# A change to a kernel

A Trainium2 kernel in raw Bass. Each change is traced through the code before it is run; then its result is given, and at the end why.

## The inputs

From the reference program:

~~~python
kernel_name = 'mk_gnn_ffn_d2_gnn_r8_84a425'
~~~

The reference program's inputs, by name, type and shape:

~~~text
x: float32 [12500, 256]
src: int32 [200000]
dst: int32 [200000]
edge_weight: float32 [200000]
L0_gnn_W: float32 [256, 256]
L0_gnn_b: float32 [256]
L0_ffn_gate_w: float32 [256, 8]
L0_ffn_gate_b: float32 [8]
L0_ffn_w1: float32 [8, 256, 1024]
L0_ffn_b1: float32 [8, 1024]
L0_ffn_w2: float32 [8, 1024, 256]
L0_ffn_b2: float32 [8, 256]
L1_gnn_W: float32 [256, 256]
L1_gnn_bias: float32 [256]
L1_gnn_gamma: float32 [256]
L1_gnn_beta: float32 [256]
L1_ffn_W_gat: float32 [256, 16]
L1_ffn_att_src: float32 [4, 4]
L1_ffn_att_dst: float32 [4, 4]
L1_ffn_b_gat: float32 [16]
L1_ffn_ln_gamma: float32 [16]
L1_ffn_ln_beta: float32 [16]
L1_ffn_W1: float32 [4, 256, 512]
L1_ffn_b1: float32 [4, 512]
L1_ffn_W2: float32 [4, 512, 256]
L1_ffn_b2: float32 [4, 256]
L1_ffn_edge_index: int32 [2, 131072]
~~~

## The kernel

This version passes the check below. Parts that the changes do not touch are left out, as marked.

~~~python
import concourse.bass as bass
from concourse import mybir
from contextlib import ExitStack
from collections import namedtuple
F32, I32, BF16, U16 = mybir.dt.float32, mybir.dt.int32, mybir.dt.bfloat16, mybir.dt.uint16
ALU, ACT, AX = mybir.AluOpType, mybir.ActivationFunctionType, mybir.AxisListType
P = 128
N, D = 12500, 256
TILES = -(-N // P)
NPAD = TILES * P
BUCKETS = TILES + 1
GROUP = 7
GROUPS = TILES // GROUP
# ... lines 14 to 17 left out
ECH = -(-(-(-EDGES // P)) // LANES) * LANES
GCH = GEDGES // P
EROWS = -(-ECH // P) * P
EPAIRS = -(-(-(-EDGES // P) + TILES) // LANES) * LANES
GPAIRS = -(-(GCH + TILES) // LANES) * LANES
EBLK, GBLK = -(-EPAIRS // P), -(-GPAIRS // P)
EXPERTS, CAP, HID = 8, -(-5 * N // (4 * 8)), 1024
SLOTS = 2048
GEXP, GHID, HEADS = 4, 512, 4
# ... lines 27 to 39 left out
    def ps(self, name, shape, dt=F32):
        return self.ctx.enter_context(self.nc.psum_tensor(f"{name}_{self.nc.next_id()}", shape, dt))
    def sem(self, name):
        s = self.nc.alloc_semaphore(f"{name}_{self.nc.next_id()}")
        self.sems.append(s)
        return s
# ... lines 46 to 54 left out
    def __init__(self, eng, sem, base=0, once=None):
        self.eng, self.sem, self.base, self.n, self.once = eng, sem, base, 0, once
# ... lines 57 to 73 left out
def bc(ap, n, axis=2):
    a = ap.unsqueeze(axis)
    shape = list(a.shape)
    shape[axis] = n
    return a.to_broadcast(shape)
def constants(nc, k):
    with Stage(nc) as s, nc.Block() as block:
        done = s.sem("constants_done")
        @block.gpsimd
        def _(pool):
# ... lines 84 to 100 left out
            nc.gpsimd.memset(k.zero[:, :], 0.0).then_inc(done, 1)
def layer_norm_in(nc, k, x, agg, table):
    xv = x.rearrange("(g j p) d -> g p j d", j=GROUP, p=P)
    tv = table[0:NPAD, :].rearrange("(g j p) d -> g p j d", j=GROUP, p=P)
    with Stage(nc) as s:
# ... lines 106 to 112 left out
        loaded = [s.sem(f"loaded{g}") for g in range(GROUPS)]
        stored = [s.sem(f"stored{h}") for h in range(2)]
        var_done, std_done, normed, chain, turned, copied, multiplied, made, zeros, offset = (s.sem(n) for n in (
            "var_done", "std_done", "normed", "chain", "turned", "copied", "multiplied", "made", "zeros", "offset"))
        rows = lambda g: slice(g * GROUP, (g + 1) * GROUP)
        with nc.Block() as block:
            @block.sync
# ... lines 120 to 126 stand in the diff
                sp.wait_ge(zeros, 16)
                for h in range(2):
                    sp.wait_ge(stored[h], GROUPS // 2 * 16)
            @block.vector
            def _(dve):
                link = Chain(dve, chain)
                link(nc.vector.memset(agg[:, TILES, :], 0.0))
                def moments(g):
                    dve.wait_ge(loaded[g], 16)
                    for j in range(GROUP):
                        link(nc.vector.bn_stats(stats[:, j, :], agg[:, g * GROUP + j, :]))
# ... lines 138 to 151 left out
            def _(pool):
                for g in range(GROUPS):
                    pool.wait_ge(normed, (g + 1) * GROUP)
                    nc.gpsimd.tensor_tensor(agg[:, rows(g), :], agg[:, rows(g), :], bc(k.b0[:, :], GROUP, 1), ALU.add).then_inc(offset, 1)
            @block.tensor
            def _(pe):
# ... lines 158 to 165 left out
                for t in range(TILES):
# ... lines 167 to 173 left out
                    ins.then_inc(multiplied, 1)
            @block.scalar
            def _(act):
# ... lines 177 to 179 left out
                def turn(t):
                    act.wait_ge(turned, t + 1)
                    if t >= 2:
                        act.wait_ge(multiplied, t - 1)
# ... lines 184 to 187 left out
                for t in range(TILES):
# ... lines 189 to 193 left out
                    act.wait_ge(multiplied, t + 1)
# ... lines 195 to 197 left out
class Planner:
    def __init__(self, s, parts, per, sums=None):
        B = BUCKETS
# ... lines 201 to 205 left out
        self.first, self.pairs, self.begin, self.rel, self.drel, self.sel = (
            s.sb(n, [P, B], F32) for n in ("first", "pairs", "begin", "rel", "drel", "sel"))
# ... lines 208 to 212 left out
def plan_store(sp, w, plan):
    sp.wait_ge(w.planned, 1)
    sp.dma_start(plan.tiles.rearrange("(b p) -> p b", p=P), w.tint[:, 0:plan.blocks], allow_slow_non_contiguous=True).then_inc(w.kept, 16)
    sp.wait_ge(w.kept, 16)
def plan_columns(nc, dve, link, k, w, plan, keys):
    B, n = BUCKETS, w.parts
    link(nc.vector.tensor_scalar(w.edge_i[0:n, :, :], keys[:, :, 0:P:P - 1], 7, None, ALU.arith_shift_right))
    link(nc.vector.tensor_copy(w.edge[0:n, :, :], w.edge_i[0:n, :, :]))
    tiles = bc(k.iota[0:n, 0:B], w.per)
    for c, (end, op) in enumerate(((1, ALU.is_lt), (0, ALU.is_le))):
        link(nc.vector.tensor_tensor(w.hit[0:n, :, :], bc(w.edge[0:n, :, end], B, 1), tiles, op))
# ... lines 224 to 226 left out
    link(nc.vector.tensor_copy(w.first[:, :], w.sums[:, 0:B]))
    link(nc.vector.tensor_tensor(w.pairs[:, :], w.sums[:, B:2 * B], w.first[:, :], ALU.subtract))
    link(nc.vector.tensor_tensor_scan(w.begin[:, :], w.pairs[:, :], w.pairs[:, :], 0.0, ALU.add, ALU.bypass))
    link(nc.vector.tensor_tensor(w.begin[:, :], w.begin[:, :], w.pairs[:, :], ALU.subtract))
    link(nc.vector.tensor_tensor(w.rel[:, :], w.first[:, :], w.begin[:, :], ALU.subtract))
    link(nc.vector.tensor_copy(w.drel[:, 0:1], w.rel[:, 0:1]))
    link(nc.vector.tensor_tensor(w.drel[:, 1:B], w.rel[:, 1:B], w.rel[:, 0:B - 1], ALU.subtract))
    m = plan.blocks
    for q in range(m):
        link(nc.vector.tensor_scalar(w.sel[:, 1:B], w.begin[:, 1:B], k.qcol[:, q:q + 1], None, ALU.is_le, ALU.add, accum_out=w.tcol[:, q:q + 1]))
        link(nc.vector.scalar_tensor_tensor(w.sel[:, :], w.begin[:, :], k.qcol[:, q:q + 1], w.drel[:, :], ALU.is_le, ALU.mult, accum_out=w.ccol[:, q:q + 1]))
    link(nc.vector.tensor_tensor(w.ccol[:, 0:m], w.ccol[:, 0:m], k.qcol[:, 0:m], ALU.add))
    link(nc.vector.tensor_scalar(plan.chunk[:, 0:m], w.ccol[:, 0:m], float(plan.chunks - 1), None, ALU.min))
# ... lines 240 to 262 stand in the diff
            @block.vector
            def _(dve):
                link = Chain(dve, chain)
                dve.wait_ge(loaded, 16)
                plan_columns(nc, dve, link, k, w, plan, raw[0:parts, :, :])
                sort_packs(nc, dve, link, k, e, ECH, packed)
E_FREE, G_FREE = 11, 10
KEY_BIAS, FIELD = 3 << 28, (1 << 14) - 1
def sort_steps(free):
    for phase in range(1, free + 8):
        yield "flip", phase
        if phase > free:
            yield "turn", phase
            for j in range(phase - 1, free - 1, -1):
# ... lines 277 to 279 left out
            yield "turn", phase
# ... lines 281 to 285 left out
class Sorter:
# ... lines 287 to 294 left out
        self.chain, self.held, self.turned = s.sem("sort_chain"), s.sem("sort_held"), s.sem("sort_turned")
        self.steps = list(sort_steps(free))
        self.links, self.swaps, self.turns = [0], [0], [0]
        for step, by in self.steps:
# ... lines 299 to 302 left out
    def phase(self, phase):
        return self.steps.index(("flip", phase)) if phase <= self.free + 7 else len(self.steps)
# ... lines 305 to 307 left out
def sort_loads(sp, w, high, low, weight, packed):
    flat = lambda v: v.rearrange("r e -> (r e)").rearrange("(p n) -> p n", p=P)
    count = high.shape[0]
    sp.dma_start(w.key[0][:, 0:count].bitcast(I32), flat(high)).then_inc(packed, 16)
    sp.dma_start(w.key[1][:, 0:count].bitcast(I32), flat(low)).then_inc(packed, 16)
    if w.weighted:
        sp.dma_start(w.pay[:, 0:count], flat(weight)).then_inc(packed, 16)
def sort_packs(nc, dve, link, k, w, count, packed):
# ... lines 316 to 331 left out
    dve.wait_ge(packed, 48 if w.weighted else 32)
# ... lines 333 to 338 left out
        step, by = w.steps[i]
# ... lines 340 to 373 left out
        step, by = w.steps[i]
# ... lines 375 to 389 left out
    def __init__(self, s, w, plan, sums=None):
        self.parts, self.width = plan.chunks * P // w.n, 3 if w.weighted else 2
        self.high, self.rec = s.sb("high", [P, w.n], I32), s.sb("rec", [P, w.n, self.width], F32)
        self.chain, self.made, self.stored = s.sem("rec_chain"), s.sem("rec_made"), s.sem("rec_stored")
        self.plan, self.columns = plan, Planner(s, self.parts, w.n // P, sums)
# ... lines 395 to 411 left out
def pack_edges(nc, k, w, high, low):
    with Stage(nc) as s, nc.Block() as block:
        packed, chain = s.sem("packed"), s.sem("chain")
        @block.sync
        def _(sp):
            sort_loads(sp, w, high, low, None, packed)
        @block.vector
        def _(dve):
            sort_packs(nc, dve, Chain(dve, chain), k, w, high.shape[0], packed)
# ... lines 421 to 425 left out
            def _(sp):
                records_stored(sp, w, r, dest)
            @block.tensor
            def _(pe):
                plan_sums(nc, pe, k, r.columns)
            @block.vector
            def _(dve):
                records_on_vector(nc, dve, k, w, r)
def pair_arrays(nc, k, plan, q, sources):
    with Stage(nc) as s:
# ... lines 436 to 441 left out
        with nc.Block() as block:
            @block.gpsimd
            def _(pool):
                for b in range(nb):
                    for n, r in enumerate(sources.rows):
                        pool.indirect_dma_start(out=got[n][:, b, :], out_offset=None, in_=r,
                                                in_offset=bass.IndirectOffsetOnAxis(ap=plan.chunk[:, b:b + 1], axis=0)).then_inc(gathered, 16)
            @block.sync
            def _(sp):
                sp.dma_start(q.tile[0:1, 0:nb * P], plan.tiles.unsqueeze(0)).then_inc(tiles, 16)
                sp.wait_ge(tiles, 16)
            @block.vector
            def _(dve):
                dve.wait_ge(gathered, 16 * nb * len(sources.rows))
                for b in range(nb):
                    if b >= 2:
                        dve.wait_ge(transposed, nf * (b - 1))
                    for f, (n, first, step) in enumerate(sources.fields):
                        src = got[n][:, b, first:first + (P - 1) * step + 1:step]
                        if f == 0:
                            ins = nc.vector.tensor_scalar(asf[:, b % 2, f, :], src, plan.shift[:, b:b + 1], None, ALU.subtract)
# ... lines 463 to 467 left out
                        nc.vector.tensor_copy(dest[:, b * P:(b + 1) * P], turned[b % 2][:, f, :]).then_inc(copied, 1)
            @block.tensor
            def _(pe):
                for b in range(nb):
                    if b >= 2:
                        pe.wait_ge(copied, nf * (b - 1))
# ... lines 474 to 480 stand in the diff
    with Stage(nc) as s:
        rows = s.sb("rows", [P, SPAN, D], F32)
        spread = s.sb("spread", [P, 2 * BANKS, P], F32)
# ... lines 484 to 491 stand in the diff
                    u = p % SPAN
                    if p >= SPAN and u % BANKS == 0:
                        pool.wait_ge(multiplied, p - SPAN + BANKS)
                    pool.indirect_dma_start(out=rows[:, u, :], out_offset=None, in_=table,
                                            in_offset=bass.IndirectOffsetOnAxis(ap=q.row[:, p:p + 1], axis=0)).then_inc(gathered[u], 16)
            @block.vector
            def _(dve):
                def spread_weights(g):
                    if g >= 2:
                        dve.wait_ge(multiplied, (g - 1) * BANKS)
                    for u in range(BANKS):
                        p = g * BANKS + u
                        nc.vector.tensor_scalar(spread[:, p % (2 * BANKS), :], k.iota[:, :], q.place[:, p:p + 1],
                                                q.weight[:, p:p + 1], ALU.is_equal, ALU.mult).then_inc(spread_done, 1)
                regs = [dve.alloc_register(f"tile{n}_{nc.next_id()}") for n in range(4)]
                def add(g):
                    for u in range(BANKS):
# ... lines 509 to 511 left out
                        dve.wait_ge(multiplied, p + 1)
                        if p:
                            dve.wait_ge(added, p)
                        sum_t = agg[:, bass.ds(tiles[u % 4], 1), :].rearrange("p o d -> p (o d)")
                        nc.vector.tensor_tensor(sum_t, sum_t, part[:, u, 0:D], ALU.add).then_inc(added, 1)
                if not begun:
                    nc.vector.memset(agg[:, :, :], 0.0).then_inc(ready, 1)
                    dve.wait_ge(ready, 1)
# ... lines 520 to 526 left out
            def _(pe):
                for p in range(EPAIRS):
                    u = p % SPAN
                    pe.wait_ge(spread_done, p + 1)
                    if p >= BANKS:
                        pe.wait_ge(added, p - BANKS + 1)
                    pe.wait_ge(gathered[u], p // SPAN * 16 + 16)
                    nc.tensor.matmul(part[:, p % BANKS, 0:D], spread[:, p % (2 * BANKS), :], rows[:, u, :], start=True, stop=True).then_inc(multiplied, 1)
                    if p % BANKS == BANKS - 1:
                        g = p // BANKS
                        for i in range(share(g), share(g + 1)):
                            if w.steps[i][0] == "turn":
                                pe.wait_ge(added, p + 1)
# ... lines 540 to 543 left out
                def _(act):
                    sort_holds(act, lambda out, src: nc.scalar.activation(out, src, ACT.Copy), w, first, last)
def turn_weights(nc, k, pairs):
    with Stage(nc) as s:
        nat = s.sb("nat", [P, 2, D], F32)
        turned = [s.ps(f"turned{n}", [P, P]) for n in range(2)]
        loaded, transposed, copied = s.sem("loaded"), s.sem("transposed"), s.sem("copied")
        with nc.Block() as block:
            @block.sync
            def _(sp):
                for n, (w, _) in enumerate(pairs):
                    if n:
                        sp.wait_ge(transposed, 4 * n)
                    sp.dma_start(nat[:, :, :], w.rearrange("(c p) i -> p c i", p=P)).then_inc(loaded, 16)
            @block.tensor
            def _(pe):
                for m in range(4 * len(pairs)):
                    c, i = m % 4 // 2, m % 2
                    pe.wait_ge(loaded, 16 * (m // 4 + 1))
                    if m >= 2:
                        pe.wait_ge(copied, m - 1)
                    nc.tensor.transpose(turned[m % 2][:, :], nat[:, c, i * P:(i + 1) * P], k.ident[:, :]).then_inc(transposed, 1)
            @block.vector
            def _(dve):
                for m in range(4 * len(pairs)):
                    c, i = m % 4 // 2, m % 2
                    dve.wait_ge(transposed, m + 1)
                    nc.vector.tensor_copy(pairs[m // 4][1][:, i, c * P:(c + 1) * P], turned[m % 2][:, :]).then_inc(copied, 1)
def load_small(nc, k, loads):
    with Stage(nc) as s, nc.Block() as block:
        loaded = s.sem("loaded")
        @block.sync
        def _(sp):
            for sbuf, dram in loads:
                sp.dma_start(sbuf, dram).then_inc(loaded, 16)
            sp.wait_ge(loaded, 16 * len(loads))
def update_nodes(nc, k, head, x_old, x_new, f_new, w, width, bias, result):
    rows = lambda v: v[0:NPAD, :].rearrange("(g j p) d -> g p j d", j=GROUP, p=P)
# ... lines 582 to 588 left out
    with Stage(nc) as s:
# ... lines 590 to 606 left out
        loaded, x_stored, f_stored, r_stored, fetched = ([s.sem(f"{n}{h}") for h in range(2)] for n in (
            "loaded", "x_stored", "f_stored", "r_stored", "fetched"))
        turns = GROUPS // 2
        with nc.Block() as block:
            @block.sync
            def _(sp):
                sp.wait_ge(go, 1)
                def turn(i, again):
                    for h in range(2):
# ... lines 616 to 618 left out
                        sp.dma_start(x[h][:, :, :], at(xo, i * 2 + h)).then_inc(loaded[h], 16)
# ... lines 620 to 639 left out
                def _(pool):
                    pool.wait_ge(go, 1)
                    def turn(i, again):
                        for h in range(2):
                            if again:
                                hold(pool, go, x_done, i * 2 + h - 1)
                            nc.gpsimd.tensor_copy(idx[:, h, :], head.rows[:, bass.ds((i * 2 + h) * GROUP, GROUP)]).then_inc(staged, 1)
                            hold(pool, go, staged, i * 2 + h + 1)
                            for j in range(GROUP):
                                pool.indirect_dma_start(out=y[h][:, j, :], out_offset=None, in_=head.table,
                                                        in_offset=bass.IndirectOffsetOnAxis(ap=idx[:, h, j:j + 1], axis=0)).then_inc(fetched[h], 16)
                    turn(0, False)
                    with pool.Fori(1, turns) as i:
                        turn(i, True)
# ... lines 654 to 679 left out
            def _(act):
# ... lines 681 to 683 left out
                def turn(i, again):
# ... lines 685 to 690 left out
                    for h in range(2):
                        act.wait_ge(var_done, i * 2 + h + 1)
                        nc.scalar.activation(std[:, :], mv[:, :, 1], ACT.Sqrt, bias=k.eps[:, :]).then_inc(std_done, 1)
                        for j in range(GROUP):
# ... lines 695 to 701 left out
                            else:
                                hold(act, go, tail_done, i * 2 * GROUP + n + 1)
                                nc.scalar.activation(result[:, bass.ds(i * 2 * GROUP + n, 1), :].rearrange("p o w -> p (o w)"),
                                                     tail_ps[n % 2][:, 0:width], ACT.Copy).then_inc(tail_used, 1)
# ... lines 706 to 757 left out
def update_first(nc, k, agg, x1, f1, logits):
    rows = lambda v: v[0:NPAD, :].rearrange("(g j p) d -> g p j d", j=GROUP, p=P)
    xv, fv = rows(x1), rows(f1)
    B = 3
    with Stage(nc) as s:
# ... lines 763 to 769 left out
        f_stored = [s.sem(f"f_stored{h}") for h in range(B)]
        var_done, std_done, normed, chain, turned, copied, multiplied, made = (s.sem(n) for n in (
            "var_done", "std_done", "normed", "chain", "turned", "copied", "multiplied", "made"))
        with nc.Block() as block:
            @block.sync
            def _(sp):
                for g in range(GROUPS):
                    sp.dma_start(xv[g, :, :, :], agg[:, g * GROUP:(g + 1) * GROUP, :]).then_inc(x_stored, 16)
                    sp.wait_ge(normed, (g + 1) * GROUP)
                    sp.dma_start(fv[g, :, :, :], f[g % B][:, :, :]).then_inc(f_stored[g % B], 16)
                sp.wait_ge(x_stored, GROUPS * 16)
                for h in range(B):
                    sp.wait_ge(f_stored[h], len(range(h, GROUPS, B)) * 16)
            @block.vector
            def _(dve):
# ... lines 785 to 791 left out
                for g in range(GROUPS):
# ... lines 793 to 796 left out
                    if g >= B:
                        dve.wait_ge(turned, (g - B + 1) * GROUP)
                        dve.wait_ge(f_stored[g % B], g // B * 16)
# ... lines 800 to 803 left out
            def _(pe):
# ... lines 805 to 812 left out
                for t in range(TILES):
# ... lines 814 to 821 left out
                    ins.then_inc(multiplied, 1)
            @block.scalar
            def _(act):
# ... lines 825 to 827 left out
                def turn(t):
                    act.wait_ge(turned, t + 1)
                    if t >= 2:
                        act.wait_ge(multiplied, t - 1)
# ... lines 832 to 835 left out
                for t in range(TILES):
# ... lines 837 to 841 left out
                    act.wait_ge(multiplied, t + 1)
                    nc.scalar.activation(logits[:, t, :], out_ps[t % 2][:, 0:EXPERTS], ACT.Copy).then_inc(made, 1)
# ... lines 844 to 852 left out
        chain, shifted, exped, hot_done, counted = (s.sem(n) for n in ("chain", "shifted", "exped", "hot_done", "counted"))
# ... lines 854 to 856 left out
            def _(act):
                act.wait_ge(shifted, 1)
                nc.scalar.activation(prob[:, :, :], prob[:, :, :], ACT.Exp).then_inc(exped, 1)
            @block.tensor
            def _(pe):
                pe.wait_ge(hot_done, 1)
                for c in range(2):
                    rhs = hot[:, c * T // 2:(c + 1) * T // 2, :].rearrange("p t e -> p (t e)")
                    nc.tensor.matmul(ranks[:, c, 0:half], k.before[:, :], rhs, start=True, stop=True)
                    nc.tensor.matmul(tots[:, c, 0:half], k.ones[:, :], rhs, start=True, stop=True).then_inc(counted, 1)
# ... lines 867 to 901 left out
def dispatch_tokens(nc, k, f, send, dest, w, first, last):
    fv = f[0:NPAD, :].rearrange("(g j p) d -> g p j d", j=GROUP, p=P)
    with Stage(nc) as s:
        rows = [s.sb(f"rows{h}", [P, GROUP, D], F32) for h in range(2)]
        idx = s.sb("idx", [P, 2, GROUP], I32)
        staged, go = s.sem("staged"), s.sem("go")
        loaded, sent = ([s.sem(f"{n}{h}") for h in range(2)] for n in ("loaded", "sent"))
        sort_ps = [s.ps(f"sort_ps{h}", [P, 512])[:, :] for h in range(2)]
        turns = GROUPS // 2
        with nc.Block() as block:
            @block.sync
            def _(sp):
                def turn(i, again):
                    for h in range(2):
                        if again:
                            hold(sp, go, sent[h], i * 16 * GROUP)
                        sp.dma_start(rows[h][:, :, :], fv[bass.ds(i * 2 + h, 1), :, :, :].rearrange("o p j d -> (o p) j d")).then_inc(loaded[h], 16)
                turn(0, False)
                with sp.Fori(1, turns) as i:
                    turn(i, True)
            @block.gpsimd
            def _(pool):
                pool.sem_inc(go, 1)
                def turn(i, again):
                    for h in range(2):
# ... lines 927 to 931 left out
                        for j in range(GROUP):
                            pool.indirect_dma_start(out=dest, out_offset=bass.IndirectOffsetOnAxis(ap=idx[:, h, j:j + 1], axis=0),
                                                    in_=rows[h][:, j, :], in_offset=None,
                                                    bounds_check=EXPERTS * SLOTS - 1, oob_is_err=False).then_inc(sent[h], 16)
# ... lines 936 to 941 left out
            def _(dve):
                sort_on_vector(nc, dve, w, first, last, sort_ps)
            @block.scalar
            def _(act):
                sort_holds(act, lambda out, src: nc.scalar.activation(out, src, ACT.Copy), w, first, last)
            @block.tensor
            def _(pe):
                for i in range(first, last):
                    if w.steps[i][0] == "turn":
                        sort_turn(nc, pe, k, w, i, sort_ps)
# ... lines 952 to 961 left out
def run_experts(nc, k, xbuf, w1, b1, w2, b2, ybuf, w, first, plan, dest):
    W, FC, BLOCKS = 512, HID // P, SLOTS // 512
# ... lines 964 to 967 left out
    last = len(w.steps)
# ... lines 969 to 1081 left out
            def _(dve):
                sort_on_vector(nc, dve, w, first, last, sort_ps)
                records_on_vector(nc, dve, k, w, r)
            @block.gpsimd
            def _(pool):
                sort_holds(pool, nc.gpsimd.tensor_copy, w, first, last)
def node_statistics(nc, k, sums, gain, offset, params):
    bias, gamma, beta = params
    turns = GROUPS // 2
    with Stage(nc) as s:
        mean, var, std, tmp = (s.sb(n, [P, D], F32) for n in ("mean", "var", "std", "tmp"))
        dev = [s.sb(f"dev{h}", [P, GROUP, D], F32) for h in range(2)]
        rows = [s.sb(f"row{n}", [P, D], F32) for n in range(3)]
        last = s.sb("last", [P, P], F32)
        sum_ps, sq_ps = s.ps("sum_ps", [P, 512]), s.ps("sq_ps", [P, 512])
        loaded, go, summed, dev_done, squared, used, chain, var_done, std_done, mask_done = (s.sem(n) for n in (
            "loaded", "go", "summed", "dev_done", "squared", "used", "chain", "var_done", "std_done", "mask_done"))
        with nc.Block() as block:
            @block.sync
            def _(sp):
                for r, v in zip(rows, params):
                    sp.dma_start(r[:, :], v.unsqueeze(0).to_broadcast([P, D])).then_inc(loaded, 16)
            @block.gpsimd
            def _(pool):
                nc.gpsimd.affine_select(out=last[:, :], in_=k.ones[:, :], compare_op=ALU.is_gt, fill=0.0,
                                        base=N - (TILES - 1) * P, pattern=[[0, P]], channel_multiplier=-1).then_inc(mask_done, 1)
# ... lines 1108 to 1129 left out
            def _(act):
                act.sem_inc(go, 1)
                with act.Fori(0, turns) as i:
                    for h in range(2):
                        act.wait_ge(dev_done, i * 2 + h + 1)
                        nc.scalar.activation(dev[h][:, :, :], dev[h][:, :, :], ACT.Square).then_inc(squared, 1)
                act.wait_ge(var_done, 1)
                nc.scalar.activation(std[:, :], var[:, :], ACT.Sqrt, bias=k.eps[:, :]).then_inc(std_done, 1)
            @block.vector
            def _(dve):
                link = Chain(dve, chain)
                dve.wait_ge(go, 1)
                dve.wait_ge(loaded, 48)
# ... lines 1143 to 1163 left out
def attention_table(nc, k, a, heads, mine, target, table):
    W = HEADS * GEXP
    with Stage(nc) as s:
# ... lines 1167 to 1169 left out
        loaded, chain, made, stored = (s.sem(n) for n in ("loaded", "chain", "made", "stored"))
        with nc.Block() as block:
            @block.sync
            def _(sp):
                for r, name in zip(att, ("L1_ffn_att_src", "L1_ffn_att_dst")):
                    sp.dma_start(r[:, :], a[name].rearrange("h e -> (h e)").unsqueeze(0).to_broadcast([P, W])).then_inc(loaded, 16)
                sp.wait_ge(made, 1)
                sp.dma_start(table.rearrange("(t p) w -> p t w", p=P), mine[:, :, :]).then_inc(stored, 16)
                sp.wait_ge(stored, 16)
            @block.vector
            def _(dve):
                link = Chain(dve, chain)
                dve.wait_ge(loaded, 32)
# ... lines 1183 to 1187 left out
                left, first = mine[:, :, W:W + HEADS], W + HEADS
# ... lines 1189 to 1196 left out
def attend_maxima(nc, k, q, table, fetched, top):
    turns = GPAIRS // LANES
    W, S = HEADS * GEXP, 3 * HEADS
    with Stage(nc) as s:
        idx = s.sb("idx", [P, LANES], I32)
        rows = s.sb("rows", [P, LANES, W + HEADS + S], F32)
# ... lines 1203 to 1211 left out
        go, staged, taken, turned, copied, away_done, listed, chain, used, drained = (s.sem(n) for n in (
            "go", "staged", "taken", "turned", "copied", "away_done", "listed", "chain", "used", "drained"))
        with nc.Block() as block:
            @block.gpsimd
            def _(pool):
                pool.wait_ge(go, 2)
                with pool.Fori(0, turns) as i:
                    for h in range(2):
                        hold(pool, go, taken, i * 2 + h + 1)
                        nc.gpsimd.tensor_copy(idx[:, h * HALF:(h + 1) * HALF], q.row[:, bass.ds(i * LANES + h * HALF, HALF)]).then_inc(staged, 1)
                        hold(pool, go, staged, i * 2 + h + 1)
                        for u in range(h * HALF, (h + 1) * HALF):
                            pool.indirect_dma_start(out=rows[:, u, :], out_offset=None, in_=table,
                                                    in_offset=bass.IndirectOffsetOnAxis(ap=idx[:, u:u + 1], axis=0)).then_inc(gathered[u], 16)
# ... lines 1226 to 1242 left out
            def _(pe):
                pe.sem_inc(listed, 2 * HALF)
                pe.wait_ge(go, 2)
                with pe.Fori(0, turns) as i:
                    for h in range(2):
# ... lines 1248 to 1251 left out
                        for v in range(HALF):
# ... lines 1253 to 1259 left out
                            nc.tensor.matmul(all_ps[u % 4][:, :, :], away[:, u, :], bc(far[:, :], HEADS, 1), start=False, stop=True).then_inc(listed, 1)
            @block.vector
            def _(dve):
# ... lines 1263 to 1288 left out
                last = turns * 2 - 1
# ... lines 1290 to 1292 left out
def attend_self(nc, k, mine, target, top, parts, sums):
    W, T = HEADS * GEXP, TILES
# ... lines 1295 to 1297 left out
        chain, shifted, exped = (s.sem(n) for n in ("chain", "shifted", "exped"))
# ... lines 1299 to 1324 left out
            def _(act):
                act.wait_ge(shifted, 1)
                nc.scalar.activation(own[:, :, :], own[:, :, :], ACT.Exp).then_inc(exped, 1)
def attend_sums(nc, k, q, fetched, parts, sums):
    count, body = GPAIRS // HALF, 4
    W = HEADS * GEXP
    with Stage(nc) as s:
# ... lines 1332 to 1339 left out
        go, hot_done, widened, turned, copied, scored, chain, shifted, exped, valued, summed, added = (s.sem(n) for n in (
# ... lines 1341 to 1351 left out
        with nc.Block() as block:
            @block.vector
            def _(dve):
# ... lines 1355 to 1361 left out
                def back(g, h):
                    tiles = load_tiles(nc, dve, q, g * HALF, regs)
                    for u in range(HALF):
# ... lines 1365 to 1367 left out
                        dve.wait_ge(added, (g + 1) * HALF + u + 1)
                        nc.vector.tensor_tensor(sum_t, sum_t, sum_ps[h % 2][:, u, 0:W + HEADS], ALU.add).then_inc(added, 1)
                def step(g, h, ahead):
# ... lines 1371 to 1390 left out
                    for j in range(HEADS):
                        nc.vector.tensor_tensor(v[:, :, j * GEXP:(j + 1) * GEXP], edges[:, :, j * GEXP:(j + 1) * GEXP],
                                                bc(v[:, :, W + j], GEXP), ALU.mult).then_inc(valued, 1)
                dve.sem_inc(added, HALF + 2)
# ... lines 1395 to 1420 left out
            def _(pe):
# ... lines 1422 to 1435 left out
                def step(g, h, ahead):
# ... lines 1437 to 1442 left out
                    pe.wait_ge(added, g * HALF + 2)
# ... lines 1444 to 1451 left out
def attention_gates(nc, k, a, sums, gate, chosen):
    W, T, E = HEADS * GEXP, TILES, GEXP
    with Stage(nc) as s:
# ... lines 1455 to 1460 left out
        loaded, chain, var_done, std_done, gap_done, exped = (s.sem(n) for n in (
            "loaded", "chain", "var_done", "std_done", "gap_done", "exped"))
        with nc.Block() as block:
            @block.sync
            def _(sp):
                for r, name in zip(row, ("L1_ffn_b_gat", "L1_ffn_ln_gamma", "L1_ffn_ln_beta")):
                    sp.dma_start(r[:, :], a[name].unsqueeze(0).to_broadcast([P, W])).then_inc(loaded, 16)
            @block.scalar
            def _(act):
                act.wait_ge(var_done, 1)
                nc.scalar.activation(var[:, :], var[:, :], ACT.Sqrt, bias=k.eps[:, :]).then_inc(std_done, 1)
                act.wait_ge(gap_done, 1)
                nc.scalar.activation(b[:, :], m2[:, :], ACT.Exp).then_inc(exped, 1)
            @block.vector
            def _(dve):
                link = Chain(dve, chain)
                dve.wait_ge(loaded, 48)
# ... lines 1478 to 1499 left out
                for m, hot in ((m1, hot1), (m2, hot2)):
                    link(nc.vector.tensor_reduce(m[:, :], sc[:, :, :], AX.X, ALU.max))
                    link(nc.vector.tensor_tensor(pick[:, :, :], sc[:, :, :], bc(m[:, :], E), ALU.is_equal))
                    link(nc.vector.tensor_tensor(pick[:, :, :], pick[:, :, :], bc(order[:, :], T, 1), ALU.mult))
                    link(nc.vector.tensor_reduce(b[:, :], pick[:, :, :], AX.X, ALU.max))
                    link(nc.vector.tensor_tensor(hot[:, :, :], pick[:, :, :], bc(b[:, :], E), ALU.is_equal))
# ... lines 1506 to 1511 left out
                link(nc.vector.reciprocal(m1[:, :], m1[:, :]))
                link(nc.vector.tensor_tensor(b[:, :], b[:, :], m1[:, :], ALU.mult))
                link(nc.vector.tensor_tensor(chosen[:, :, :], hot1[:, :, :], hot2[:, :, :], ALU.add))
                link(nc.vector.tensor_tensor(hot1[:, :, :], hot1[:, :, :], bc(m1[:, :], E), ALU.mult))
                link(nc.vector.tensor_tensor(hot2[:, :, :], hot2[:, :, :], bc(b[:, :], E), ALU.mult))
                link(nc.vector.tensor_tensor(gate[:, :, :], hot1[:, :, :], hot2[:, :, :], ALU.add))
# ... lines 1518 to 1524 stand in the diff
    with Stage(nc) as s:
        pair, rank, run, tot = (s.sb(n, [P, T, C], F32) for n in ("pair", "rank", "run", "tot"))
        first = s.sb("first", [P, C], F32)
        whole, count = s.sb("whole", [P, C], I32), s.sb("count", [P, C], F32)
        cls, at = s.sb("cls", [P, GTILES], F32), s.sb("at", [P, 2, GTILES], F32)
        place = s.sb("place", [P, T], F32)
        ranks, tots = s.ps("ranks", [P, 2, 512]), s.ps("tots", [P, 2, 512])
        chain, paired, counted = (s.sem(n) for n in ("chain", "paired", "counted"))
        with nc.Block() as block:
            @block.tensor
            def _(pe):
                pe.wait_ge(paired, 1)
                for c in range(2):
                    rhs = pair[:, c * T // 2:(c + 1) * T // 2, :].rearrange("p t e -> p (t e)")
                    nc.tensor.matmul(ranks[:, c, 0:half], k.before[:, :], rhs, start=True, stop=True)
                    nc.tensor.matmul(tots[:, c, 0:half], k.ones[:, :], rhs, start=True, stop=True).then_inc(counted, 1)
            @block.vector
            def _(dve):
# ... lines 1543 to 1545 left out
                dve.sem_inc(paired, 1)
# ... lines 1547 to 1568 left out
                link(nc.vector.tensor_tensor(rank[:, :, :], rank[:, :, :], bc(count[:, :], T, 1), ALU.add))
# ... lines 1570 to 1573 left out
                for c in range(1, C):
                    link(nc.vector.scalar_tensor_tensor(cls[:, :], k.iota[:, 0:GTILES], first[:, c:c + 1], cls[:, :], ALU.is_ge, ALU.add))
# ... lines 1576 to 1580 left out
                link(nc.vector.tensor_scalar(at[:, 1, :], at[:, 1, :], 1.0, None, ALU.add))
                link(nc.vector.tensor_copy(tiles[:, :], at[0:1, :, :].rearrange("p n t -> p t n")))
def send_pairs(nc, k, x, f, both, send, dest):
    view = lambda v: v[0:NPAD, :].rearrange("(g j p) d -> g p j d", j=GROUP, p=P)
    xv, fv = view(x), view(f)
    B = 3
# ... lines 1587 to 1593 stand in the diff
                for g in range(GROUPS):
                    h = g % B
                    if g >= B:
                        sp.wait_ge(sent[h], g // B * 16 * GROUP)
                    sp.dma_start(rows[h][:, :, 0:D], xv[g, :, :, :]).then_inc(loaded[h], 16)
# ... lines 1599 to 1609 stand in the diff
                    h = g % B
                    pool.wait_ge(loaded[h], (g // B + 1) * 32)
                    pool.wait_ge(filled, g + 1)
                    for j in range(GROUP):
                        t = g * GROUP + j
                        pool.indirect_dma_start(out=dest, out_offset=bass.IndirectOffsetOnAxis(ap=send[:, t:t + 1], axis=0),
                                                in_=rows[h][:, j, :], in_offset=None).then_inc(sent[h], 16)
                for h in range(B):
                    pool.wait_ge(sent[h], len(range(h, GROUPS, B)) * 16 * GROUP)
def run_gated_experts(nc, k, a, rows_in, tiles, out):
    FC, R = GHID // P, 4
    with Stage(nc) as s:
# ... lines 1622 to 1625 left out
        x = [s.sb(f"x{h}", [P, GROW], F32) for h in range(R)]
# ... lines 1627 to 1633 left out
        weights, turned, copied, picked, hid_mult, hid_done, y_mult, y_done, row_done, numbered, chain = (s.sem(n) for n in (
            "weights", "turned", "copied", "picked", "hid_mult", "hid_done", "y_mult", "y_done", "row_done", "numbered", "chain"))
        loaded, sent = ([s.sem(f"{n}{h}") for h in range(R)] for n in ("loaded", "sent"))
# ... lines 1637 to 1640 left out
        with nc.Block() as block:
            @block.sync
            def _(sp):
                def load(t):
                    h = t % R
                    if t >= R:
                        sp.wait_ge(sent[h], t // R * 16)
                    sp.dma_start(x[h][:, :], rows_in[t * P:(t + 1) * P, :]).then_inc(loaded[h], 16)
                load(0)
                for e in range(GEXP):
                    sp.dma_start(w1[:, e, :, :], a["L1_ffn_W1"][e, :, :].rearrange("(c p) f -> p c f", p=P)).then_inc(weights, 16)
                    sp.dma_start(w2[:, e, :, :], a["L1_ffn_W2"][e, :, :].rearrange("(c p) d -> p c d", p=P)).then_inc(weights, 16)
                    sp.dma_start(b1[:, e, :], a["L1_ffn_b1"][e, :].rearrange("(c p) -> p c", p=P), allow_slow_non_contiguous=True).then_inc(weights, 16)
                    sp.dma_start(b2[:, e, :], a["L1_ffn_b2"][e:e + 1, :].to_broadcast([P, D])).then_inc(weights, 16)
                for t in range(1, GTILES):
                    load(t)
            @block.tensor
            def _(pe):
                def turn_rows(t):
                    pe.wait_ge(loaded[t % R], (t // R + 1) * 16)
# ... lines 1661 to 1712 left out
            def _(dve):
# ... lines 1714 to 1726 left out
                for t in range(GTILES):
# ... lines 1728 to 1730 left out
                    dve.wait_ge(loaded[h], (t // R + 1) * 16)
# ... lines 1732 to 1745 left out
            def _(pool):
                for t in range(GTILES):
                    h = t % R
                    pool.wait_ge(row_done, t + 1)
                    pool.indirect_dma_start(out=out, out_offset=bass.IndirectOffsetOnAxis(ap=idx[:, h:h + 1], axis=0),
                                            in_=x[h][:, 0:D], in_offset=None,
                                            bounds_check=NPAD - 1, oob_is_err=False).then_inc(sent[h], 16)
                for h in range(R):
                    pool.wait_ge(sent[h], len(range(h, GTILES, R)) * 16)
# ... lines 1755 to 1758 left out
        def _(dve):
            own = mine[:, :, HEADS * GEXP:HEADS * GEXP + HEADS]
            for n in range(2):
                nc.vector.tensor_copy(top[:, 0:TILES, n, :], own).then_inc(done, 1)
            nc.vector.memset(top[:, TILES, :, :], 0.0).then_inc(done, 1)
# ... lines 1764 to 1766 left out
def program(nc, a, out, scratch):
    with ExitStack() as ctx:
        k = Kept()
        def const(name, shape, dt):
            return ctx.enter_context(nc.sbuf_tensor(name, shape, dt))
        k.iota_i = const("iota_i", [P, P], I32)
        k.iota = const("iota", [P, P], F32)
        k.ones = const("ones", [P, P], F32)
        k.ident = const("ident", [P, P], F32)
        k.ident_bf = const("ident_bf", [P, P], BF16)
# ... lines 1777 to 1783 stand in the diff
        def plan(name, pairs, blocks, chunks):
            return Plan(pairs, blocks, chunks, scratch(f"tiles_{name}", [blocks * P], I32),
                        const(f"chunk_{name}", [P, blocks], I32), const(f"shift_{name}", [P, blocks], F32))
        plans = [plan("a", EPAIRS, EBLK, ECH), plan("e", EPAIRS, EBLK, ECH), plan("g", GPAIRS, GBLK, GCH)]
        sorted_e, sorted_g = scratch("sorted_e", [ECH * P, 3], F32), scratch("sorted_g", [GCH * P, 2], F32)
        paired = scratch("paired", [GTILES * P, GROW], F32)
        xbuf, ybuf = scratch("xbuf", [EXPERTS * SLOTS, D], F32), scratch("ybuf", [EXPERTS * SLOTS, D], F32)
        by_target = Fields(rows=[a["dst"], a["src"], a["w"]], fields=[(0, 0, 1), (1, 0, 1), (2, 0, 1)])
        by_source = Fields(rows=[sorted_e.rearrange("(c e) f -> c (e f)", e=P)], fields=[(0, 1, 3), (0, 0, 3), (0, 2, 3)])
        k.w0t = const("w0t", [P, 2, D], F32)
        k.b0 = const("b0", [P, D], F32)
        k.gate_w = const("gate_w", [P, 2, EXPERTS], F32)
        k.gate_b = const("gate_b", [1, EXPERTS], F32)
        k.w1g = const("w1g", [P, 2, D], F32)
        k.big = const("big", [P, 1], F32)
        k.small = const("small", [P, 1], F32)
        k.send = const("send", [P, TILES], I32)
        k.fetch = const("fetch", [P, TILES], I32)
        k.scale = const("scale", [P, TILES], F32)
        row = lambda v: v.unsqueeze(0)
        halves = lambda v: v.rearrange("(c p) o -> p c o", p=P)
        load_small(nc, k, [(k.b0[:, :], row(a["L0_gnn_b"]).to_broadcast([P, D])), (k.gate_w[:, :, :], halves(a["L0_ffn_gate_w"])),
                           (k.gate_b[:, :], row(a["L0_ffn_gate_b"])), (k.w1g[:, :, :], halves(a["L1_gnn_W"]))])
        turn_weights(nc, k, [(a["L0_gnn_W"], k.w0t)])
        x1, x2 = scratch("x1", [NPAD, D], F32), scratch("x2", [NPAD, D], F32)
        f1 = scratch("f1", [NPAD, D], F32)
        sorting = Stage(nc)
        sorting.__enter__()
        by_src = Sorter(sorting, E_FREE, True)
# ... lines 1813 to 1823 stand in the diff
                route_tokens(nc, k, logits, k.send, k.fetch, k.scale)
        dispatch_tokens(nc, k, f1, k.send, xbuf, by_src, by_src.phase(E_FREE + 1), by_src.phase(E_FREE + 2))
        run_experts(nc, k, xbuf, a["L0_ffn_w1"], a["L0_ffn_b1"], a["L0_ffn_w2"], a["L0_ffn_b2"], ybuf,
# ... lines 1827 to 1833 stand in the diff
        k.gat_w = const("gat_w", [P, 2, W], F32)
        k.gate, k.chosen = const("gate", [P, TILES, GEXP], F32), const("chosen", [P, TILES, GEXP], F32)
        k.both = const("both", [P, TILES, 3], F32)
        k.pair_tiles = const("pair_tiles", [1, GTILES, 2], I32)
        load_small(nc, k, [(k.gat_w[:, :, :], halves(a["L1_ffn_W_gat"]))])
        x3, f3 = scratch("x3", [NPAD, D], F32), scratch("f3", [NPAD, D], F32)
        with Stage(nc) as s0:
            heads = s0.sb("heads", [P, TILES, W], F32)
            with Stage(nc) as s:
                agg = s.sb("agg1", [P, BUCKETS, D], F32)
                with Stage(nc) as s3:
                    by_dst = Sorter(s3, G_FREE, False)
                    pack_edges(nc, k, by_dst, a["gdst"], a["gsrc"])
# ... lines 1847 to 1853 stand in the diff
                    node_statistics(nc, k, agg, gain, offset, (a["L1_gnn_bias"], a["L1_gnn_gamma"], a["L1_gnn_beta"]))
                    update_nodes(nc, k, Normed(kind="batch_norm", sums=agg, gain=gain, offset=offset), x2, x3, f3,
                                 k.gat_w, W, None, heads)
            with Stage(nc) as s:
                table = scratch("gat", [NPAD, W + 4 * HEADS], F32)
                mine, target = s.sb("mine", [P, TILES, W + 4 * HEADS], F32), s.sb("target", [P, BUCKETS, HEADS], F32)
                top, parts = s.sb("top", [P, BUCKETS, 2, HEADS], F32), s.sb("parts", [P, BUCKETS, 3, 2 * HEADS], BF16)
                sums = s.sb("sums", [P, BUCKETS, 2, W + HEADS], F32)
                attention_table(nc, k, a, heads, mine, target, table)
                with Stage(nc) as s2:
                    q = pair_buffers(s2, GBLK)
                    fetched = s2.sb("fetched", [P, GPAIRS, W + HEADS], F32)
                    pair_arrays(nc, k, plans[2], q, Fields(rows=[sorted_g.rearrange("(c e) f -> c (e f)", e=P)],
                                                                     fields=[(0, 1, 2), (0, 0, 2)]))
                    start_maxima(nc, k, mine, top)
                    attend_maxima(nc, k, q, table, fetched, top)
# ... lines 1870 to 1872 left out
        route_pairs(nc, k, k.gate, k.chosen, k.send, k.both, k.pair_tiles)
# ... lines 1874 to 1899 left out
        return nc.dram_tensor(name, shape, dt, kind="Internal").ap()
# ... lines 1901 to 1903 left out
~~~

## The check

Each version is built for the chip and then run in the instruction-level simulator with its race detector on. The run must end, and the outputs must be finite and agree with the reference within bounds. A version can fail by a data race, a semaphore race, a deadlock, NaN or inf, wrong values, a read of memory that it has not written, or a refusal by the build. The simulator fills memory that was never written with NaN and refuses most reads of bytes that still belong to an earlier tile.

## Change 1, to the kernel above

~~~diff
--- before.py
+++ after.py
@@ -120,7 +120,7 @@
             def _(sp):
                 for g in range(GROUPS):
                     sp.dma_start(agg[:, rows(g), :], xv[g, :, :, :]).then_inc(loaded[g], 16)
-                sp.dma_start(table[NPAD:NPAD + P, :], k.zero[:, :]).then_inc(zeros, 16)
+                sp.dma_start(table[NPAD:NPAD + P, :], k.zero[:, 0:D]).then_inc(zeros, 16)
                 for g in range(GROUPS):
                     sp.wait_ge(made, (g + 1) * GROUP)
                     sp.dma_start(tv[g, :, :, :], res[g % 2][:, :, :]).then_inc(stored[g % 2], 16)
@@ -240,23 +240,19 @@
     link(nc.vector.tensor_scalar(plan.shift[:, 0:m], w.tcol[:, 0:m], float(P), None, ALU.mult))
     link(nc.vector.tensor_copy(w.tint[:, 0:m], w.tcol[:, 0:m]))
     dve.sem_inc(w.planned, 1)
-PART = 103
-def plan_targets(nc, k, a, plan, xbuf, paired, e):
+def plan_targets(nc, k, a, plan, e):
     parts = ECH * P // (1 << E_FREE)
     per = ECH // parts
     with Stage(nc) as s:
         raw = s.sb("raw", [P, per, P], I32)
-        loaded, packed, chain, zeroed = s.sem("loaded"), s.sem("packed"), s.sem("chain"), s.sem("zeroed")
+        loaded, packed, chain = s.sem("loaded"), s.sem("packed"), s.sem("chain")
         w = Planner(s, parts, per)
         with nc.Block() as block:
             @block.sync
             def _(sp):
                 sp.dma_start(raw[0:parts, :, :], a["dst"][0:ECH, :].rearrange("(p c) e -> p c e", c=per)).then_inc(loaded, 16)
                 sort_loads(sp, e, a["src"][0:ECH, :], a["dst"][0:ECH, :], a["w"][0:ECH, :], packed)
-                sp.dma_start(xbuf.rearrange("(p r) d -> p r d", p=P), bc(k.zero[:, :], EXPERTS * SLOTS // P, 1)).then_inc(zeroed, 16)
-                sp.dma_start(paired.rearrange("(p r) w -> p (r w)", p=P).rearrange("p (r d) -> p r d", d=PART), bc(k.zero[:, 0:PART], GTILES * GROW // PART, 1)).then_inc(zeroed, 16)
                 plan_store(sp, w, plan)
-                sp.wait_ge(zeroed, 32)
             @block.tensor
             def _(pe):
                 plan_sums(nc, pe, k, w)
@@ -474,7 +470,7 @@
                     for f in range(nf):
                         pe.wait_ge(made, nf * b + f + 1)
                         nc.tensor.transpose(turned[b % 2][:, f, :], asf[:, b % 2, f, :], k.ident[:, :]).then_inc(transposed, 1)
-def aggregate_edges(nc, k, table, q, agg, begun, w, first, last):
+def aggregate_edges(nc, k, table, q, agg, begun, w, first, last, clear):
     groups = EPAIRS // BANKS
     SPAN = RING * BANKS
     share = lambda g: first + (last - first) * min(g, groups - 2) // (groups - 2)
@@ -484,8 +480,20 @@
         part = s.ps("part", [P, BANKS, 512])
         sort_ps = [part[:, h, :] for h in range(2)]
         gathered = [s.sem(f"gathered{u}") for u in range(SPAN)]
-        ready, spread_done, multiplied, added = (s.sem(n) for n in ("ready", "spread_done", "multiplied", "added"))
+        ready, spread_done, multiplied, added, cleared = (s.sem(n) for n in ("ready", "spread_done", "multiplied", "added", "cleared"))
         with nc.Block() as block:
+            @block.sync
+            def _(sp):
+                n = 0
+                for rows_out, width in clear:
+                    v = rows_out.rearrange("(c p r) w -> c p (r w)", p=P, c=rows_out.shape[0] // P).rearrange("c p (r d) -> c p r d", d=width)
+                    for c in range(v.shape[0]):
+                        if n >= 2:
+                            sp.wait_ge(cleared, 16 * (n - 1))
+                        sp.dma_start(v[c, :, :, :], bc(k.zero[:, 0:width], v.shape[2], 1)).then_inc(cleared, 16)
+                        n += 1
+                if n:
+                    sp.wait_ge(cleared, 16 * n)
             @block.gpsimd
             def _(pool):
                 for p in range(EPAIRS):
@@ -1518,7 +1526,7 @@
 PAIRS = [(i, j) for i in range(GEXP) for j in range(i + 1, GEXP)]
 CLASSES = len(PAIRS)
 GTILES = TILES + CLASSES - 1
-GROW = 2 * D + 3
+GROW = 2 * D + 8
 def route_pairs(nc, k, gate, chosen, send, both, tiles):
     T, C = TILES, CLASSES
     half = T // 2 * C
@@ -1587,7 +1595,7 @@
     with Stage(nc) as s:
         rows = [s.sb(f"rows{h}", [P, GROUP, GROW], F32) for h in range(B)]
         loaded, sent = ([s.sem(f"{n}{h}") for h in range(B)] for n in ("loaded", "sent"))
-        filled = s.sem("filled")
+        filled, cleared = s.sem("filled"), s.sem("cleared")
         with nc.Block() as block:
             @block.sync
             def _(sp):
@@ -1599,11 +1607,14 @@
                     sp.dma_start(rows[h][:, :, D:2 * D], fv[g, :, :, :]).then_inc(loaded[h], 16)
             @block.vector
             def _(dve):
+                for h in range(B):
+                    nc.vector.memset(rows[h][:, :, 2 * D:GROW], 0.0).then_inc(cleared, 1)
+                dve.wait_ge(cleared, B)
                 for g in range(GROUPS):
                     h = g % B
                     if g >= B:
                         dve.wait_ge(sent[h], g // B * 16 * GROUP)
-                    nc.vector.tensor_copy(rows[h][:, :, 2 * D:GROW], both[:, g * GROUP:(g + 1) * GROUP, :]).then_inc(filled, 1)
+                    nc.vector.tensor_copy(rows[h][:, :, 2 * D:2 * D + 3], both[:, g * GROUP:(g + 1) * GROUP, :]).then_inc(filled, 1)
             @block.gpsimd
             def _(pool):
                 for g in range(GROUPS):
@@ -1777,7 +1788,7 @@
         k.before = const("before", [P, P], F32)
         k.qcol_i = const("qcol_i", [P, EBLK], I32)
         k.qcol = const("qcol", [P, EBLK], F32)
-        k.zero = const("zero", [P, D], F32)
+        k.zero = const("zero", [P, GROW // 2], F32)
         k.eps = const("eps", [P, 1], F32)
         constants(nc, k)
         f0 = scratch("f0", [NPAD + P, D], F32)
@@ -1813,11 +1824,11 @@
         with Stage(nc) as s:
             agg = s.sb("agg", [P, BUCKETS, D], F32)
             layer_norm_in(nc, k, a["x"], agg, f0)
-            plan_targets(nc, k, a, plans[0], xbuf, paired, by_src)
+            plan_targets(nc, k, a, plans[0], by_src)
             with Stage(nc) as s2:
                 q = pair_buffers(s2, EBLK)
                 pair_arrays(nc, k, plans[0], q, by_target)
-                aggregate_edges(nc, k, f0, q, agg, True, by_src, 0, by_src.phase(E_FREE + 1))
+                aggregate_edges(nc, k, f0, q, agg, True, by_src, 0, by_src.phase(E_FREE + 1), [(xbuf, D), (paired, GROW // 2)])
             with Stage(nc) as s2:
                 logits = s2.sb("logits", [P, TILES, EXPERTS], F32)
                 update_first(nc, k, agg, x1, f1, logits)
@@ -1827,7 +1838,7 @@
                     by_src, by_src.phase(E_FREE + 2), plans[1], sorted_e)
         sorting.__exit__(None, None, None)
         h1 = scratch("h1", [NPAD + P, D], F32)
-        load_small(nc, k, [(h1[NPAD:NPAD + P, :], k.zero[:, :])])
+        load_small(nc, k, [(h1[NPAD:NPAD + P, :], k.zero[:, 0:D])])
         update_nodes(nc, k, Routed(kind="experts", table=ybuf, rows=k.fetch, scale=k.scale), x1, x2, None,
                      k.w1g, D, None, h1)
         W = HEADS * GEXP
@@ -1847,7 +1858,7 @@
                     with Stage(nc) as s2:
                         q = pair_buffers(s2, EBLK)
                         pair_arrays(nc, k, plans[1], q, by_source)
-                        aggregate_edges(nc, k, h1, q, agg, False, by_dst, 0, len(by_dst.steps))
+                        aggregate_edges(nc, k, h1, q, agg, False, by_dst, 0, len(by_dst.steps), [])
                     write_records(nc, k, by_dst, plans[2], sorted_g)
                 with Stage(nc) as s2:
                     gain, offset = s2.sb("gain", [P, D], F32), s2.sb("offset", [P, D], F32)
~~~

### Trace

1. The diff in order.
- `layer_norm_in`: the zero store reads `k.zero[:, 0:D]`, semaphore `zeros`.
- `plan_targets`: two DRAM-clearing DMAs, `zeroed`, `PART` and two parameters go.
- `aggregate_edges`: new parameter `clear`, new semaphore `cleared`, new sync block writing DRAM from `k.zero`.
- `GROW` goes from 515 to 520, changing `rows`, `x` and `paired`.
- `send_pairs`: new `cleared`, three memsets, a wait, and a copy narrowed to `2 * D:2 * D + 3`.
- `k.zero` becomes `[P, GROW // 2]`, that is [128, 260].
- The calls are adapted; `h1`'s pad reads `k.zero[:, 0:D]`.

2. Shapes of `k.zero` readers. `table[NPAD:NPAD + P, :]` is [128, 256] and the source `k.zero[:, 0:D]` is [128, 256]. `h1[NPAD:NPAD + P, :]` is the same. The whole tile is written by `nc.gpsimd.memset(k.zero[:, :], 0.0)` in `constants`, so columns 256 to 259 hold zeros too. Its `Block` precedes every reader.

3. The removed block. `zeroed` was incremented by the two removed DMAs and waited by `sp.wait_ge(zeroed, 32)`; all three go together. `plan_store` still waits on `kept`. Nothing is left waiting on a missing increment.

4. The views of `clear`. `TILES` is 98 and `CLASSES` is 6, so `GTILES` is 103. For `(xbuf, D)`: 16384 rows give c = 128, r = 1, and v is [128, 128, 1, 256]. The source is `bc(k.zero[:, 0:256], 1, 1)`, [128, 1, 256]. For `(paired, 260)`: 13184 rows give c = 103, r = 1, a row of 520 splits into r = 2, d = 260, and v is [103, 128, 2, 260]. The source is [128, 2, 260] with a repeated middle dimension. A repeated source is allowed by the Trainium skill's DMA page; only a repeated destination element is a hazard. Partitions stay in dimension 0. All 128 * 128 and 103 * 128 rows are covered exactly once, so the clearing is complete.

5. Who touches those DRAM bytes meanwhile? In `aggregate_edges` gpsimd gathers from `table`, here `f0`, into `rows`. Vector, tensor and scalar work on SBUF and PSUM. `xbuf` is next written by `dispatch_tokens` and `paired` by the pair routing, both in later blocks. `sp.wait_ge(cleared, 16 * n)` with n = 231 demands 3696, the sum of all increments, so every clear has landed before this queue leaves the block. Data ordering holds.

6. The waits inside the loop: which DMAs can meet each? By hand:
- c = 0, n = 0: issue DMA 0, +16. No wait.
- n = 1: issue DMA 1, +16. No wait.
- n = 2: `sp.wait_ge(cleared, 16 * (n - 1))` is a wait for 16. DMA 0 and DMA 1 are both issued and nothing waited for either, so up to 32 increments may come.
- n = 3: wait for 32 with DMAs 0, 1, 2 issued, up to 48.
- n = 128, the first chunk of `paired`: wait for 2032 with 128 DMAs issued, up to 2048.
- n = 230, the last: wait for 3664 with 230 issued, up to 3680.
At n = 2 the value 16 may be made of DMA 0's sixteen, of DMA 1's sixteen, or of some of each.

7. Does the one sync queue order the two completions? The DMA page of the Trainium skill ("DMA: Bandwidth & Descriptors") says completion is not FIFO per issuing engine, and warns that two DMAs in flight sharing one semaphore let a wait for the earlier one pass on the later one's increments; it asks for one semaphore per in-flight slot. DMA 0 and DMA 1 each have 128 partitions and use 16 engines which finish independently. Issue order therefore does not tell whose increments fill the 16. The wait is meant as "all but the last have completed" and does not establish that.

8. Is the ambiguity harmless? For the data, yes: the chunks are disjoint, the source is constant, and the final wait is total. The wait only throttles. The check, though, names a semaphore race on its own, a wait that different increments can meet, with no requirement of a corrupted byte. Compare the printed waits: `loaded` in `layer_norm_in` is one semaphore per group, `stored[h]` and `f_stored[h]` are per slot, `gathered[u]` is per slot, and `packed`, `x_stored` and `gathered` in `pair_arrays` are waited at the full sum issued. The new intermediate wait is of another shape: it asks for less than what has been issued on that semaphore. No line closes this suspicion.

9. Deadlock in the same loop? Each wait asks for at most what was issued before it, so it is always met. `spread_done`, `added` and `multiplied` do not depend on SP. The second call passes `[]`: n stays 0, no instruction is issued, and the block is empty.

10. `send_pairs`. The memsets write columns 512 to 519 of three tiles, `cleared` reaches 3 from one in-order engine, and `dve.wait_ge(cleared, B)` asks for all 3, so this count has one meaning. The copy then writes 512 to 514, shape [128, 7, 3] matching `both`. The loads write 0:256 and 256:512, disjoint bytes. For g = 0 the scatter waits `loaded[0]` 32 and `filled` 1, and the copy follows the memset wait, so columns 515 to 519 are zeros when read. At g = 3 the tail columns keep their zeros, since only three columns are rewritten. The scattered row is 520 wide, equal to `paired`'s row.

11. `run_gated_experts`. `x[h][:, :]` and `rows_in[...]` are both 520 wide. The lines that use the tail columns are left out. Space grows by 16 bytes for `k.zero`, 420 for `rows` and 80 for `x`; the total cannot be formed.

12. Weighing. Shapes, coverage, initialization and data order close. What remains is `sp.wait_ge(cleared, 16 * (n - 1))`, met first at n = 2 in the first `aggregate_edges`, where two unordered DMAs feed one semaphore and the wait asks for half of their sum. The forecast is a semaphore race report there, on every schedule in which the detector examines it. The remaining doubt is whether the detector treats DMAs from one queue as ordered; if so the version should pass, its riskiest access then being the clear of `paired`, closed by the final full wait.

Verdict before the run: it fails with a semaphore race (chance of passing: 33 in 100).

### Result

The version failed with a semaphore race.

~~~text
SemaphoreRace: SP (I-2844) waits for semaphore $139 cleared_2837 >= 16, which can be met by SP (I-2841) (incremented it to 16) and also by SP (I-2842) (incremented it to 32): on hardware the wait may pass after either.
~~~

## Trying a fix

Steps 6 and 7 found it: at n = 2, `sp.wait_ge(cleared, 16 * (n - 1))` asks for 16 on $139, which I-2841 or I-2842, the two unordered clears, may supply. Each slot of the two-deep throttle needs its own semaphore and a full count.

~~~diff
--- before.py
+++ after.py
@@ -481,5 +481,6 @@
         sort_ps = [part[:, h, :] for h in range(2)]
         gathered = [s.sem(f"gathered{u}") for u in range(SPAN)]
-        ready, spread_done, multiplied, added, cleared = (s.sem(n) for n in ("ready", "spread_done", "multiplied", "added", "cleared"))
+        ready, spread_done, multiplied, added = (s.sem(n) for n in ("ready", "spread_done", "multiplied", "added"))
+        cleared = [s.sem(f"cleared{h}") for h in range(2)]
         with nc.Block() as block:
             @block.sync
@@ -490,9 +491,10 @@
                     for c in range(v.shape[0]):
                         if n >= 2:
-                            sp.wait_ge(cleared, 16 * (n - 1))
-                        sp.dma_start(v[c, :, :, :], bc(k.zero[:, 0:width], v.shape[2], 1)).then_inc(cleared, 16)
+                            sp.wait_ge(cleared[n % 2], n // 2 * 16)
+                        sp.dma_start(v[c, :, :, :], bc(k.zero[:, 0:width], v.shape[2], 1)).then_inc(cleared[n % 2], 16)
                         n += 1
                 if n:
-                    sp.wait_ge(cleared, 16 * n)
+                    for h in range(2):
+                        sp.wait_ge(cleared[h], (n + 1 - h) // 2 * 16)
             @block.gpsimd
             def _(pool):
~~~

Before clear n, its slot has been given n // 2 clears, so the wait asks for their full sum and the next increment comes after it. With n = 231 the final waits ask for 1856 and 1840, covering 116 and 115 clears. The empty list still issues nothing. One more semaphore is needed; $139 suggests room among 256. A hidden fault in the left-out lines or the wider SBUF rows is the remaining risk. Chance of passing: 88 in 100.

The patched version passed the check.

The pass confirms that the two-semaphore throttle and its final waits satisfy the check; the patched version was not run on a chip. The patch cures the fault: each wait asks for all that its slot was given, with no added order and no part of the change given up. "$139 suggests room among 256" was a guess that the build has now borne out.

## Why change 1 failed

The ground of the rule is from the DMA page of the Trainium skill: completion is not FIFO per issuing engine. So a wait on a shared semaphore names its DMAs only when every increment that it does not count is ordered after the wait or after the increments that it counts. Before the change, `sp.wait_ge(zeroed, 32)` in `plan_targets` took the full sum of both clearing DMAs.

On a chip the failing version's data would likely be unharmed (not run): the chunks are disjoint, the source `k.zero` is constant, and `sp.wait_ge(cleared, 16 * n)` takes all 231 DMAs. Only the throttle would be looser.

The trace in hindsight. The forecast was right, by the real cause. Steps 6 and 7 decided it, and they hold. Recounted, 2032 of 2048, 3664 of 3680, the total 3696, and the 16, 420 and 80 added bytes hold. The result settles the doubt in step 12: the detector did not take these two DMAs from one queue as ordered. It also confirms step 8: harmless data does not excuse the wait. The patched version keeps the views, the `k.zero` shape and the `send_pairs` memsets, and passes with them. Step 11 leaves the tail columns and the space total to left-out lines, and the pass settles both for the check.

To carry over. When a change throttles DMAs with a lagging wait such as "all but the last", compare the value asked with the sum already issued on that semaphore. If less is asked, and the surplus increments are not ordered after those that the wait counts, one cure is to give each in-flight slot its own semaphore, even where the data cannot be hurt.
